# A change to a kernel

A Trainium2 kernel in raw Bass. Each change is traced through the code before it is run; then its result is given, and at the end why.

## The inputs

From the reference program:

~~~python
kernel_name = 'mk_adj_resnorm_d1_adj_r2_b0c785'
_drawn_inputs = setup_inputs
def setup_inputs(seed: int=0):
    np.random.seed(seed)
    _w = jnp.asarray
    def _rec_inputs():
        import jax
        import jax.numpy as jnp
        _gk = jax.random.key(seed)
        x = -0.0005207 + 1.001 * jax.random.normal(jax.random.fold_in(_gk, 1), (4096, 128), jnp.float32)
        _a = jax.random.bernoulli(jax.random.fold_in(_gk, 2), 0.00390625, (4096, 4096))
        _a = jnp.logical_or(_a, jnp.swapaxes(_a, -1, -2))
        _a = jnp.logical_or(_a, jnp.eye(4096, dtype=bool))
        adj = _a.astype(jnp.int32)
        return (x, adj)
    x, adj = _rec_inputs()
    def _L0_gnn_setup():
        import jax, jax.numpy as jnp
        import numpy as np
        N = 4096
        IN_CH = 128
        HID = 128
        NEG_INF = -1000000000.0
        key = jax.random.key(seed)
        ks = jax.random.split(key, 7)
        inlayer = jax.random.normal(ks[0], (N, IN_CH), dtype=jnp.float32)
        adj_mat = jax.random.randint(ks[1], (N, N), 0, 2, dtype=jnp.int32)
        s0 = (6.0 / (IN_CH + HID)) ** 0.5
        s1 = (6.0 / (HID + 1)) ** 0.5
        W = jax.random.uniform(ks[2], (HID, IN_CH), jnp.float32, -s0, s0)
        w1 = jax.random.uniform(ks[3], (1, HID), jnp.float32, -s1, s1)
        b1 = jax.random.uniform(ks[4], (1,), jnp.float32, -s1, s1)
        w2 = jax.random.uniform(ks[5], (1, HID), jnp.float32, -s1, s1)
        b2 = jax.random.uniform(ks[6], (1,), jnp.float32, -s1, s1)
        return {'inlayer': inlayer, 'adj_mat': adj_mat, 'W': W, 'w1': w1, 'b1': b1, 'w2': w2, 'b2': b2}
    _L0_gnn_all = _L0_gnn_setup()
    _L0_gnn_in = {k: v for k, v in _L0_gnn_all.items() if k in ('W', 'w1', 'b1', 'w2', 'b2')}
    del _L0_gnn_all
    return {'x': x, 'adj': adj, 'L0_gnn_W': _L0_gnn_in['W'], 'L0_gnn_w1': _L0_gnn_in['w1'], 'L0_gnn_b1': _L0_gnn_in['b1'], 'L0_gnn_w2': _L0_gnn_in['w2'], 'L0_gnn_b2': _L0_gnn_in['b2']}
def setup_inputs(seed=0):
    import zlib
    import numpy as np
    out = dict(_drawn_inputs(seed))
    spreads = {}
    factors = {}
    for name, (base, spread) in spreads.items():
        noise = np.random.default_rng([zlib.crc32(name.encode()), seed]).standard_normal(out[name].shape)
        drawn = base * np.exp(spread * noise) if base else spread * noise
        out[name] = jnp.asarray(drawn.astype(out[name].dtype))
    for name, factor in factors.items():
        out[name] = (out[name] * factor).astype(out[name].dtype)
    return out
~~~

## The kernel

This version passes the check below. Parts that the changes do not touch are left out, as marked.

~~~python
from contextlib import ExitStack
import concourse.bass as bass
from concourse import mybir
ALU = mybir.AluOpType
ACT = mybir.ActivationFunctionType
F32 = mybir.dt.float32
F16 = mybir.dt.float16
BF16 = mybir.dt.bfloat16
FP8 = mybir.dt.float8e5
I32 = mybir.dt.int32
U32 = mybir.dt.uint32
I8 = mybir.dt.int8
AX_X = mybir.AxisListType.X
P = 128
SQ = 32
NEG_SLOPE = 0.01
NEG_INF = 1.0e9
EPS = 1.0e-5
SCALE = 64.0
LOW = 2048.0
TINY = 2.0 ** -60
F2_SPAN = 13.8
F_ABS = 31.0
X_MAX = 510.0
X_MIN = 0.25
EDGE = -68.0
MINUS = 0x3C3C3C3C
PLUS = 0x80808080
def gat_kernel(nc, x, adj, W, w1, b1, w2, b2, out):
    N, D = x.shape
    NT = N // P
    QT = 4
    NQ = NT // QT
    A = P // SQ
    JA = N // A
    NK = JA // SQ
    KB = 4
    NB = NK // KB
    G = P // SQ
    DV = D + 1
    BCH = 4
    CN = NK // BCH
    NXB = NK // KB
    TB = G * JA
# ... lines 45 to 49 left out
    with ExitStack() as ctx:
        def sb(name, shape, dt):
            return ctx.enter_context(nc.sbuf_tensor(name, shape, dt))
        def sem(name):
            return ctx.enter_context(nc.semaphore(name))
        nat = sb("nat", [P, QT, TB], I32)
        mn = sb("mn", [P, 2, TB], I8)
        sgn = sb("sgn", [P, QT, TB], I8)
        msk = sb("msk", [P, QT, 2, TB], I8)
# ... lines 59 to 66 left out
        ybuf = post.rearrange("p s m c d -> p (s m c d)")[:, 0:NK * D].rearrange("p (h n d) -> p h n d", h=BCH, n=CN)
        mn_w = [mn[:, i].bitcast(U32) for i in range(2)]
        sgn_w = [sgn[:, i].bitcast(U32) for i in range(QT)]
        turned = [msk[:, i, 1].bitcast(U32) for i in range(QT)]
# ... lines 71 to 99 left out
        be = sb("be", [P, NK], F32)
# ... lines 101 to 121 left out
        ps = ctx.enter_context(nc.psum_tensor("ps", [P, 8, 512], F32))
        STAT_BANK = (3, 7)
        FIRST = 2
# ... lines 125 to 131 left out
        xn_in = sem("xn_in")
        nat_in = [sem(f"nat_in{i}") for i in range(QT)]
        ident_zero = sem("ident_zero")
        same_step = sem("same_step")
# ... lines 136 to 168 left out
        ea_ready = sem("ea_ready")
        y_act = sem("y_act")
        y_ready = [sem(f"y_ready{m}") for m in range(2)]
        hi_ready = [sem(f"hi_ready{m}") for m in range(2)]
        table_ready = [sem(f"table_ready{m}") for m in range(2)]
# ... lines 174 to 176 left out
        sign_ready = sem("sign_ready")
        cast_done = sem("cast_done")
        comb_done = sem("comb_done")
        turn_done = sem("turn_done")
        plus_ready = sem("plus_ready")
        minus_made = sem("minus_made")
# ... lines 183 to 217 left out
        def xl_chunk(h):
            return xl.rearrange("p (n d) -> p n d", n=NK)[:, h * CN:(h + 1) * CN, :]
        EARLY = 4
        AHEAD = 3
        block = ctx.enter_context(nc.Block())
        def fast(eng):
            eng.wait_ge(flag_ready, 1)
            return eng.value_load(flag[0:1, 0:1], min_val=0, max_val=1)
        def apart(eng):
            eng.sem_inc(steps_begun[eng.engine], 1)
        def load_x(eng, a, h):
            bs = slice(h * NB // BCH, (h + 1) * NB // BCH)
            eng.dma_start(xl[a * SQ:(a + 1) * SQ, :].rearrange("r (b n) -> r b n", b=NB)[:, bs],
                          x_cols[a][:, bs]).then_inc(xl_in[h], 16)
        def load_part(eng, t, c, a):
            dst = nat[a * SQ:(a + 1) * SQ, c, :].rearrange("s (g c) -> s g c", g=G)
            eng.dma_start(dst, adj_v[t, a]).then_inc(nat_in[c], 16)
        def store_last(eng, c, w, g):
            eng.dma_start(out_g[NQ - 1, g][:, c:c + w],
                          post[g * SQ:(g + 1) * SQ, 1, 0, c:c + w, 0:D]).then_inc(last_stored, 16)
        @block.sync
        def _(sp):
            def load_near(t, c):
                for a in range(A // 2):
                    load_part(sp, t, c, a)
            def load_tile(q, c):
                sp.wait_ge(cast_done, QT * q + c - QT + 1)
                apart(sp)
                load_near(QT * q + c, c)
# ... lines 247 to 256 left out
                def load_quad(q, first=0):
                    for c in range(first, QT):
                        load_tile(q, c)
# ... lines 260 to 262 left out
                with sp.Fori(2, NQ // 2) as turn:
                    load_quad(2 * turn)
                    load_quad(2 * turn + 1)
                sp.wait_ge(out_ready, NQ - 1)
                for g in range(G):
                    sp.dma_start(out_g[NQ - 2, g], ybt[g * SQ:(g + 1) * SQ, 0]).then_inc(last_stored, 16)
                for i, (c, w) in enumerate(((0, 2), (2, 1))):
                    sp.wait_ge(last_ready, i + 1)
                    for g in range(G):
                        store_last(sp, c, w, g)
                sp.wait_ge(tile_ready, 1)
                for g in range(G // 2):
                    store_last(sp, QT - 1, 1, g)
                sp.wait_ge(out_stored[0], 16 * G * (NQ // 2 - 1))
                sp.wait_ge(out_stored[1], 16 * G * (NQ // 2 - 1))
                sp.wait_ge(last_stored, 16 * G * 4)
            with sp.Else():
                for c in range(QT):
                    sp.wait_ge(nat_in[c], 16 * A * (2 if c < AHEAD else 1))
                sp.wait_ge(cast_done, EARLY)
                with sp.Fori(0, NQ) as q:
                    for c in range(QT):
                        for g in range(G):
                            sp.dma_start(nat[g * SQ:(g + 1) * SQ, 0, :], adj_g[QT * q + c, g]).then_inc(g_adj_in, 16)
                        sp.wait_ge(g_out_ready, QT * q + c + 1)
                        apart(sp)
                        for g in range(G):
                            sp.dma_start(out_g[q, g][:, c],
                                         ybt[g * SQ:(g + 1) * SQ, 1, 0, :]).then_inc(g_stored, 16)
                        sp.wait_ge(g_stored, 16 * G * (QT * q + c + 1))
                        apart(sp)
            sp.nop()
        @block.gpsimd
        def _(pool):
            pool.memset(ident[:, :], 0.0).then_inc(ident_zero, 1)
            pool.memset(ones[:, :], 1.0)
            pool.wait_ge(ident_zero, 1)
            pool.affine_select(out=ident[:, :], in_=ident[:, :], compare_op=ALU.not_equal, fill=1.0,
                               base=0, pattern=[[-1, P]], channel_multiplier=1).then_inc(consts_ready, 1)
            pool.memset(same[:, :], 1.0).then_inc(same_step, 1)
            pool.memset(mhalf[:, :], -0.5)
            pool.memset(xeps[:, D:DV], LOW * TINY)
            pool.wait_ge(same_step, 1)
            pool.affine_select(out=same[:, :], in_=same[:, :], compare_op=ALU.is_ge, fill=0.0, base=0,
                               pattern=[[-SQ, A], [0, SQ]], channel_multiplier=1).then_inc(same_step, 1)
            pool.wait_ge(same_step, 2)
            pool.affine_select(out=same[:, :], in_=same[:, :], compare_op=ALU.is_ge, fill=0.0, base=SQ - 1,
                               pattern=[[SQ, A], [0, SQ]], channel_multiplier=-1).then_inc(consts_ready, 1)
            pool.wait_ge(f1_made, 2)
            pool.wait_ge(cast_done, 2)
            for g in range(G):
                pool.dma_start(xn[g * SQ:(g + 1) * SQ, :, :], x_g[g]).then_inc(xn_in, 16)
            pool.wait_ge(f1n_ready, G)
            pool.wait_ge(gst_ready, 2)
            pool.tensor_scalar(gsum[:, :], f1n[:, :], gst[:, 0:1], None, ALU.add).then_inc(row_step, 1)
            pool.tensor_scalar(ea[:, 1, :], f1n[:, :], NEG_SLOPE, None, ALU.mult).then_inc(row_step, 1)
            pool.wait_ge(row_step, 2)
            pool.tensor_scalar(mrow[:, :], gsum[:, :], 0.0, NEG_SLOPE, ALU.min, ALU.mult).then_inc(row_step, 1)
            pool.tensor_scalar(ea[:, 0, :], gsum[:, :], 0.0, None, ALU.max).then_inc(row_step, 1)
            pool.wait_ge(row_step, 4)
            pool.tensor_tensor(mrow[:, :], mrow[:, :], ea[:, 0, :], ALU.add).then_inc(row_step, 1)
            pool.wait_ge(row_step, 5)
            pool.tensor_tensor(ea[:, 0, :], gsum[:, :], mrow[:, :], ALU.subtract)
            pool.tensor_tensor(ea[:, 1, :], ea[:, 1, :], mrow[:, :], ALU.subtract).then_inc(ea_ready, 1)
            pool.tensor_tensor(rng[:, 0:1], gst[:, 0:1], gst[:, 1:2], ALU.add).then_inc(rng_step, 1)
            pool.tensor_scalar(rng[:, 1:2], gst[:, 0:1], gst[:, 1:2], None, ALU.max).then_inc(rng_step, 1)
            pool.wait_ge(rng_step, 2)
            pool.tensor_tensor(rng[:, 1:2], rng[:, 1:2], gst[:, 2:3], ALU.add).then_inc(rng_step, 1)
            pool.tensor_scalar(rng[:, 0:1], rng[:, 0:1], F2_SPAN, None, ALU.is_le).then_inc(rng_step, 1)
            pool.tensor_scalar(rng[:, 2:3], gst[:, 3:4], X_MAX ** 2, None, ALU.is_le).then_inc(rng_step, 1)
            pool.tensor_scalar(rng[:, 3:4], gst[:, 3:4], X_MIN ** 2 * NK * D, None, ALU.is_ge).then_inc(rng_step, 1)
            pool.wait_ge(rng_step, 6)
            pool.tensor_scalar(rng[:, 1:2], rng[:, 1:2], F_ABS, None, ALU.is_le).then_inc(rng_step, 1)
            pool.tensor_tensor(rng[:, 2:3], rng[:, 2:3], rng[:, 3:4], ALU.mult).then_inc(rng_step, 1)
            pool.wait_ge(rng_step, 8)
            pool.tensor_tensor(rng[:, 0:1], rng[:, 0:1], rng[:, 1:2], ALU.mult).then_inc(rng_step, 1)
            pool.wait_ge(rng_step, 9)
            pool.tensor_scalar(flag[:, :], rng[:, 0:1], rng[:, 2:3], None, ALU.mult).then_inc(flag_ready, 1)
            go = fast(pool)
            with pool.If(go):
                def rows(q, s):
                    pool.wait_ge(mv_ready, q + 1)
                    apart(pool)
                    pool.tensor_scalar(nmr[:, s], mv[:, s, :, 0], -1.0, None, ALU.mult)
                    pool.tensor_scalar(vpe[:, :], mv[:, s, :, 1], EPS, None, ALU.add).then_inc(pool_step, 1)
                    pool.wait_ge(pool_step, 2 * q + 1)
                    pool.tensor_tensor(rstd[:, s], vpe[:, :], mhalf[:, :], ALU.pow).then_inc(pool_step, 1)
                    pool.wait_ge(pool_step, 2 * q + 2)
                    pool.tensor_tensor(nmr[:, s], nmr[:, s], rstd[:, s], ALU.mult).then_inc(rstd_ready, 1)
                def store(q, s):
                    pool.wait_ge(out_ready, q + 1)
                    apart(pool)
                    for g in range(G):
                        pool.dma_start(out_g[q, g], ybt[g * SQ:(g + 1) * SQ, s]).then_inc(out_stored[s], 16)
                rows(0, 0)
                with pool.Fori(1, NQ // 2) as turn:
                    store(2 * turn - 2, 0)
                    rows(2 * turn - 1, 1)
                    store(2 * turn - 1, 1)
                    rows(2 * turn, 0)
                for i, (c, w) in enumerate(((0, 2), (2, 1), (3, 1))):
# ... lines 364 to 366 left out
                    if c < QT - 1:
                        pool.tensor_scalar(nmr_l[:, c:c + w], mv[:, 1, c:c + w, 0], -1.0, None,
                                           ALU.mult).then_inc(last_scale_step, 1)
                        pool.wait_ge(last_scale_step, 2 * i + 1)
                        pool.wait_ge(last_rstd_ready, i + 1)
                        pool.tensor_tensor(nmr_l[:, c:c + w], nmr_l[:, c:c + w], rstd_l[:, c:c + w],
                                           ALU.mult).then_inc(last_scale_step, 1)
            with pool.Else():
                with pool.Fori(0, NT) as t:
# ... lines 376 to 382 left out
        def _(act):
# ... lines 384 to 386 left out
            act.dma_start(brow[:, 1:2], b2.partition_broadcast(1)).then_inc(brow_in, 16)
            for h in range(BCH):
                for a in range(A // 2, A):
                    load_x(act, a, h)
                if h == 1:
                    act.wait_ge(consts_ready, 1)
                    act.activation(ac[:, 0, 0:1], ones[:, 0:1], ACT.Copy)
            def load_far(t, c):
                for a in range(A // 2, A):
                    load_part(act, t, c, a)
            def signs(t, c, between=None):
                for g in range(G):
                    ins = act.activation(sgn[:, c, g * JA:(g + 1) * JA], f2b[:, :], ACT.Sign,
                                         bias=nf1l[:, bass.ds(G * t + g, 1)], scale=-1.0)
                    if g == 1 and between:
                        between()
                ins.then_inc(sign_ready, 1)
            def xT_out(b):
                act.wait_ge(x_turned, b + 1)
                act.activation(xT[:, b * 512:(b + 1) * 512], ps[:, 4 + b % 2, :], ACT.Copy,
                               accum_out=xt8[:, b:b + 1]).then_inc(xT_ready, 1)
            def square(h):
                act.wait_ge(xl_in[h], 16 * A)
                if h:
                    act.wait_ge(squares_ready, h)
                act.activation(junk[:, :], xl[:, h * CN * D:(h + 1) * CN * D], ACT.Square,
                               accum_out=squares[:, h:h + 1]).then_inc(squares_ready, 1)
            def scales(m, src):
                act.wait_ge(exp_ready, 2 - m)
                act.activation(cs[:, m, :], src[:, :], ACT.Copy, scale=SCALE * LOW).then_inc(cs_ready[m], 1)
                act.activation(btv[m][:, :, D], src[:, :], ACT.Copy, scale=SCALE).then_inc(den_hi[m], 1)
            def scale_act(h):
                act.wait_ge(cs_ready[0], 1)
                act.wait_ge(table_ready[1], h + 1)
                for i in range(CN):
                    ins = act.activation(ybuf[:, h, i], xl_chunk(h)[:, i], ACT.Copy,
                                         scale=cs[:, 0, h * CN + i:h * CN + i + 1])
                ins.then_inc(y_act, 1)
            def rows_out():
                act.wait_ge(nf1_made, 2)
                for g in range(G):
                    rows = slice(g * SQ, (g + 1) * SQ)
                    act.activation(f1n[rows, :], ps[rows, 6, 128:256].rearrange("p (t g) -> p t g", g=G)[:, :, g],
                                   ACT.Copy, scale=-1.0).then_inc(f1n_ready, 1)
                act.activation(nf1l[:, FIRST * KB:], ps[:, 6, 128 + FIRST * KB:256], ACT.Copy).then_inc(nf1l_ready, 1)
                act.wait_ge(xsum_made, 1)
                act.activation(xeps[:, 0:D], ps[:, 0, 0:D], ACT.Copy, scale=LOW * TINY / N).then_inc(xeps_ready, 1)
            def split_x(m, h):
                if m == 0 and h < 2:
                    act.wait_ge(y_act, h + 1)
                elif m == 0:
                    act.wait_ge(y_ready[0], h - 1)
                else:
                    act.wait_ge(y_ready[1], h + 1)
                act.activation(btv[m][:, h * CN:(h + 1) * CN, 0:D], ybuf[:, h], ACT.Copy,
                               scale=1.0 / LOW).then_inc(hi_ready[m], 1)
            xT_out(0)
            load_far(0, 0)
            xT_out(1)
            square(0)
            load_far(1, 1)
            xT_out(2)
            square(1)
            load_far(2, 2)
            xT_out(3)
            act.wait_ge(f2l_ready, 4)
            act.activation(de[:, :], f2l[:, :], ACT.Exp, scale=NEG_SLOPE).then_inc(exp_ready, 1)
            scales(1, de)
            square(2)
            xT_out(4)
            act.wait_ge(f2b_ready, 1)
            act.wait_ge(nf1l_ready, 1)
            signs(0, 0, between=lambda: xT_out(5))
            load_far(3, 3)
            split_x(1, 0)
            xT_out(6)
            act.wait_ge(nF2_ready, 1)
            act.activation(be[:, :], f2l[:, :], ACT.Exp, bias=nF2[:, 0:1]).then_inc(exp_ready, 1)
            scales(0, be)
            split_x(1, 1)
            act.wait_ge(cast_done, 1)
            load_far(QT, 0)
            xT_out(7)
            split_x(1, 2)
            signs(1, 1, between=lambda: split_x(1, 3))
            square(3)
            rows_out()
            scale_act(0)
            split_x(0, 0)
            act.wait_ge(cast_done, 2)
            load_far(QT + 1, 1)
            scale_act(1)
            split_x(0, 1)
            split_x(0, 2)
            split_x(0, 3)
            act.wait_ge(nf1l_ready, 2)
            signs(2, 2)
            def next_tile():
                act.wait_ge(cast_done, 3)
                load_far(QT + 2, 2)
            signs(3, 3, between=next_tile)
            act.wait_ge(ea_ready, 1)
            act.activation(ac[:, :, :], ea[:, :, :], ACT.Exp).then_inc(rows_ready, 1)
            act.wait_ge(rows_ready, 1)
            act.activation(ac[:, 0, :], ac[:, 0, :], ACT.Copy, scale=0.5).then_inc(rows_ready, 1)
            go = fast(act)
            with act.If(go):
                def ahead(q, c, n, loaded=False):
                    t, slot = QT * q + c + n, (c + n) % QT
                    act.wait_ge(comb_done, t - QT + 1)
                    if not loaded:
                        load_far(t, slot)
                    signs(t, slot)
                def evacuate(q, s, c):
                    act.wait_ge(sums_made, QT * q + c + 1)
                    if c == 0 and not (isinstance(q, int) and q < 2):
                        act.wait_ge(total_ready, q - 1)
                    for m in range(2):
                        ins = act.activation(post[:, s, m, c, :], ps[:, 2 * c + m, 0:2 * DV], ACT.Copy,
                                             scale=ac[:, m, bass.ds(QT * q + c, 1)])
                    ins.then_inc(sums_out, 1)
                def normalise(q, s):
                    act.wait_ge(rstd_ready, q + 1)
                    for c in range(QT):
                        ins = act.activation(ybt[:, s, c, :], ybt[:, s, c, :], ACT.Identity,
                                             bias=nmr[:, s, c:c + 1], scale=rstd[:, s, c:c + 1])
                    ins.then_inc(out_ready, 1)
                LEAD = 6
                def quad(q, s, leads=(LEAD,) * QT):
                    for c in range(QT):
                        if c < len(leads):
                            ahead(q, c, leads[c])
                        evacuate(q, s, c)
                        if c == 3 and not (isinstance(q, int) and q < 1):
                            normalise(q - 1, 1 - s)
                act.wait_ge(rows_ready, 2)
                ahead(0, 0, 4, True)
                evacuate(0, 0, 0)
                ahead(0, 1, 4, True)
                evacuate(0, 0, 1)
# ... lines 527 to 537 left out
                def evacuate_minus(c):
                    t = NT - QT + c
                    act.wait_ge(minus_made, t - EARLY + 1)
                    act.activation(post[:, 1, 1, c, :], ps[:, 2 * c + 1, 0:2 * DV], ACT.Copy,
                                   scale=ac[:, 1, t:t + 1]).then_inc(sums_out, 1)
                def normalise_last(i, c, w):
                    act.wait_ge(last_scale_step, 2 * (i + 1))
                    for k in range(c, c + w):
                        rows = post[:, 1, 0, k, 0:D]
                        ins = act.activation(rows, rows, ACT.Identity, bias=nmr_l[:, k:k + 1],
                                             scale=rstd_l[:, k:k + 1])
                    ins.then_inc(last_ready, 1)
# ... lines 550 to 567 left out
        def _(dve):
            def f2_products(i, n0, n1):
                w = n1 - n0
                dve.wait_ge(xl_in[n0 // CN], 16 * A)
                dve.tensor_tensor(xv.rearrange("p (n d) -> p n d", n=NK)[:, n0:n1, :],
                                  xl.rearrange("p (n d) -> p n d", n=NK)[:, n0:n1, :],
                                  vsb[:, None, 0:D].to_broadcast([P, w, D]), ALU.mult).then_inc(xv_ready, 1)
                dve.wait_ge(xv_ready, i + 1)
                dve.tensor_reduce(f2raw[:, n0:n1], xv.rearrange("p (n d) -> p n d", n=NK)[:, n0:n1, :], AX_X,
                                  ALU.add).then_inc(f2raw_ready, 1)
            def f2_biased(src, n0, n1):
                dve.tensor_scalar(f2l[:, n0:n1], src, b12[:, 1:2], None, ALU.add).then_inc(f2l_ready, 1)
            def f2_rows():
                dve.transpose(f2b.rearrange("p (b r k) -> p b k r", r=SQ, k=KB),
                              f2l.rearrange("p (b k o) -> p b k o", k=KB, o=1).to_broadcast([P, NB, KB, SQ])
                              ).then_inc(f2b_ready, 1)
            def spread_f1(part, n0, n1, bank, at):
                w = n1 - n0
                dve.wait_ge(f1_made, part + 1)
                dve.scalar_tensor_tensor(out=f1s[:, :, n0:n1],
                                         in0=ps[:, bank, None, at:at + w].to_broadcast([P, A, w]),
                                         scalar=b12[:, 0:1],
                                         in1=same.rearrange("p (a s) -> p a s", a=A)[:, :, 0:1].to_broadcast([P, A, w]),
                                         op0=ALU.add, op1=ALU.mult).then_inc(f1s_ready, 1)
            def stat_max(j, c0, c1):
                w = c1 - c0
                dve.wait_ge(stat_turned, j + 1)
                dve.tensor_reduce(stmax[0:w, j:j + 1], ps[0:w, STAT_BANK[j], P:2 * P], AX_X,
                                  ALU.max).then_inc(stmax_ready, 1)
                dve.wait_ge(stmax_ready, j + 1)
                dve.tensor_scalar(stdiag[0:w, c0:c1], ident[0:w, 0:w], stmax[0:w, j:j + 1], None,
                                  ALU.mult).then_inc(diag_ready, 1)
            def stat_out(j, c0, c1):
                dve.wait_ge(gst_made, j + 1)
                dve.tensor_copy(gst[:, c0:c1], ps[:, STAT_BANK[j], 64 + c0:64 + c1]).then_inc(gst_ready, 1)
                dve.wait_ge(gst_ready, j + 1)
            def scale_x(m, h):
                part = slice(h * CN, (h + 1) * CN)
                dve.tensor_tensor(ybuf[:, h], xl_chunk(h), cs[:, m, part, None].to_broadcast([P, CN, D]),
                                  ALU.mult).then_inc(y_ready[m], 1)
            def low_x(m, h):
                part = slice(h * CN, (h + 1) * CN)
                dve.wait_ge(hi_ready[m], h + 1)
                dve.scalar_tensor_tensor(out=btv[m][:, part, DV:DV + D], in0=btv[m][:, part, 0:D], scalar=-LOW,
                                         in1=ybuf[:, h], op0=ALU.mult, op1=ALU.add).then_inc(table_ready[m], 1)
            def low_den(m):
                dve.wait_ge(den_hi[m], 1)
                dve.scalar_tensor_tensor(out=btv[m][:, :, DV + D], in0=btv[m][:, :, D], scalar=-LOW, in1=cs[:, m, :],
                                         op0=ALU.mult, op1=ALU.add).then_inc(den_ready[m], 1)
            def cast(t, c, q):
                dve.wait_ge(nat_in[c], 16 * A * (q + 1))
                dve.tensor_scalar(mn[:, c % 2], nat[:, c], 0, EDGE, ALU.is_gt, ALU.mult).then_inc(cast_done, 1)
            def combine(t, c):
                dve.wait_ge(cast_done, t + 1)
                dve.wait_ge(sign_ready, t + 1)
                dve.scalar_tensor_tensor(out=mn_w[c % 2], in0=sgn_w[c], scalar=MINUS, in1=mn_w[c % 2],
                                         op0=ALU.bitwise_xor, op1=ALU.bitwise_and).then_inc(comb_done, 1)
            def turn(t, c):
                dve.wait_ge(comb_done, t + 1)
                if not (isinstance(t, int) and t < QT):
                    dve.wait_ge(sums_made, t - QT + 1)
                dve.transpose(turned[c].rearrange("p (b g s) -> p g b s", b=NB, g=G),
                              mn_w[c % 2].rearrange("p (g b r) -> p g b r", g=G, b=NB)).then_inc(turn_done, 1)
            def plus(t, c):
                dve.wait_ge(turn_done, t + 1)
                dve.tensor_scalar(plus_w[c], turned[c], PLUS, 1, ALU.bitwise_and,
                                  ALU.logical_shift_right).then_inc(plus_ready, 1)
            dve.wait_ge(consts_ready, 1)
            dve.tensor_reduce(pick[:, :], ident.rearrange("p (a r) -> p r a", a=A), AX_X,
                              ALU.add).then_inc(pick_ready, 1)
            dve.wait_ge(pick_ready, 1)
            dve.tensor_scalar(alike.rearrange("p (c s) -> p c s", c=A), pick[:, None, :].to_broadcast([P, A, SQ]),
                              -1.0, None, ALU.mult).then_inc(alike_ready, 1)
            dve.wait_ge(w12_made, 1)
            dve.tensor_copy(w12[:, :], ps[:, 7, 256:258]).then_inc(w12_ready, 1)
            dve.wait_ge(v_made, 1)
            dve.tensor_copy(vsb[:, :], ps[:, 6, 0:D + 4]).then_inc(vsb_ready, 1)
            dve.wait_ge(vsb_ready, 1)
            f2_products(0, KB, 2 * KB)
            f2_products(1, 3 * KB, 4 * KB)
            f2_products(2, 2 * CN, 3 * CN)
            dve.wait_ge(f1_made, 1)
            f2_biased(ps[:, 0, F2_AT[0]:F2_AT[0] + KB], 0, KB)
            dve.wait_ge(f2raw_ready, 1)
            f2_biased(f2raw[:, KB:2 * KB], KB, 2 * KB)
            dve.wait_ge(consts_ready, 2)
            spread_f1(0, 0, FIRST * KB, 0, 0)
            f2_products(3, 3 * CN, 4 * CN)
            dve.wait_ge(f2_made, 1)
            f2_biased(ps[:, 7, F2_AT[1]:F2_AT[1] + KB], 2 * KB, 3 * KB)
            dve.wait_ge(f2raw_ready, 4)
            f2_biased(f2raw[:, 3 * KB:], 3 * KB, NK)
            dve.wait_ge(f2l_ready, 4)
            dve.tensor_reduce(stat[:, 0:1], f2l[:, :], AX_X, ALU.max)
            dve.tensor_reduce(stat[:, 1:2], f2l[:, :], AX_X, ALU.min, negate=True).then_inc(stat_ready, 1)
            f2_rows()
            dve.wait_ge(nf1_made, 1)
            dve.tensor_copy(nf1l[:, 0:FIRST * KB], ps[:, 6, 384:384 + FIRST * KB]).then_inc(nf1l_ready, 1)
            dve.wait_ge(cs_ready[1], 1)
            scale_x(1, 0)
            stat_max(0, 0, 2)
            scale_x(1, 1)
            stat_out(0, 0, 2)
            dve.tensor_scalar(nF2[:, :], gst[:, 0:1], -1.0, None, ALU.mult).then_inc(nF2_ready, 1)
            cast(0, 0, 0)
            low_den(1)
            combine(0, 0)
            low_x(1, 0)
            turn(0, 0)
            scale_x(1, 2)
            low_x(1, 1)
            scale_x(1, 3)
            low_x(1, 2)
            spread_f1(1, FIRST * KB, NK, 7, 0)
            dve.wait_ge(xT_ready, NB)
            dve.tensor_reduce(xt1[:, :], xt8[:, :], AX_X, ALU.add).then_inc(xt1_ready, 1)
            low_x(1, 3)
            cast(1, 1, 0)
            combine(1, 1)
            dve.wait_ge(f1n_ready, G)
            dve.tensor_reduce(stat[:, 2:3], f1n[:, :], AX_X, ALU.max, apply_absolute_value=True)
            dve.wait_ge(squares_ready, BCH)
            dve.tensor_reduce(stat[:, 3:4], squares[:, :], AX_X, ALU.add).then_inc(stat_ready, 1)
            turn(1, 1)
            dve.wait_ge(cs_ready[0], 1)
            low_den(0)
            scale_x(0, 2)
            stat_max(1, 2, 4)
            scale_x(0, 3)
            plus(0, 0)
            low_x(0, 0)
            plus(1, 1)
            stat_out(1, 2, 4)
            low_x(0, 1)
            low_x(0, 2)
            low_x(0, 3)
            cast(2, 2, 0)
            combine(2, 2)
            dve.wait_ge(y_act, 2)
            turn(2, 2)
            plus(2, 2)
            cast(3, 3, 0)
            combine(3, 3)
            dve.wait_ge(y_ready[0], 2)
            turn(3, 3)
            plus(3, 3)
            go = fast(dve)
            with dve.If(go):
                def pair(u, q, h):
                    for t, c in [(2 * u + i, 2 * h + i) for i in range(2)]:
                        cast(t, c, q)
                        combine(t, c)
                        turn(t, c)
                        plus(t, c)
                def moments(q, s):
                    if isinstance(q, int) and q == 0:
                        dve.wait_ge(xn_in, 16 * G)
                        dve.wait_ge(xeps_ready, 1)
                    dve.wait_ge(sums_out, QT * (q + 1))
                    dve.tensor_tensor(post[:, s, 0], post[:, s, 0], post[:, s, 1], ALU.add).then_inc(sums_added, 1)
                    dve.wait_ge(sums_added, q + 1)
                    dve.tensor_tensor(post[:, s, 1, :, 0:DV], post[:, s, 0, :, DV:2 * DV],
                                      xeps[:, None, :].to_broadcast([P, QT, DV]), ALU.add).then_inc(low_lifted, 1)
                    dve.wait_ge(low_lifted, q + 1)
                    dve.scalar_tensor_tensor(out=ntot[:, :, :], in0=post[:, s, 1, :, 0:DV], scalar=1.0 / LOW,
                                             in1=post[:, s, 0, :, 0:DV], op0=ALU.mult,
                                             op1=ALU.add).then_inc(total_ready, 1)
                    dve.wait_ge(total_ready, q + 1)
                    dve.reciprocal(rec[:, :], ntot[:, :, D]).then_inc(rec_ready, 1)
                    dve.wait_ge(rec_ready, q + 1)
                    if not (isinstance(q, int) and q < 2):
                        dve.wait_ge(out_stored[s], 8 * G * (q - s))
                    apart(dve)
                    for c in range(QT):
                        dve.scalar_tensor_tensor(out=ybt[:, s, c, :], in0=ntot[:, c, 0:D], scalar=rec[:, c:c + 1],
                                                 in1=xn[:, bass.ds(QT * q + c, 1), :].rearrange("p o d -> p (o d)"),
                                                 op0=ALU.mult, op1=ALU.add).then_inc(y_done, 1)
                    dve.wait_ge(y_done, QT * (q + 1))
                    for c in range(QT):
                        dve.bn_stats(bns[:, s, c, :], ybt[:, s, c, :]).then_inc(bn_step, 1)
                    dve.wait_ge(bn_step, QT * (q + 1))
                    apart(dve)
                    for c in range(QT):
                        ins = dve.bn_aggr(mv[:, s, c, :], bns[:, s, c, :])
                    ins.then_inc(mv_ready, 1)
                def quad(q, s):
                    pair(2 * q, q, 0)
                    moments(q - 2, s)
                    pair(2 * q + 1, q, 1)
                pair(2, 1, 0)
                pair(3, 1, 1)
                quad(2, 0)
# ... lines 760 to 765 left out
                def step(ins):
                    nonlocal steps
                    steps += 1
                    ins.then_inc(last_step, 1)
                def finish(c, w):
                    total, rows = post[:, s, 1, c:c + w, DV:2 * DV], post[:, s, 0, c:c + w, 0:D]
                    step(dve.scalar_tensor_tensor(out=total, in0=low_part(c, w), scalar=1.0 / LOW,
                                                  in1=post[:, s, 0, c:c + w, 0:DV], op0=ALU.mult, op1=ALU.add))
                    dve.wait_ge(last_step, steps)
                    step(dve.reciprocal(rec_l[:, c:c + w], total[:, :, D]))
                    dve.wait_ge(last_step, steps)
                    for i in range(w):
                        step(dve.scalar_tensor_tensor(out=rows[:, i], in0=total[:, i, 0:D],
                                                      scalar=rec_l[:, c + i:c + i + 1], in1=xn[:, QT * q + c + i, :],
                                                      op0=ALU.mult, op1=ALU.add))
                    dve.wait_ge(last_step, steps)
                    for i in range(w):
# ... lines 783 to 789 left out
                def low_part(c, w):
                    return post[:, s, 1, c:c + w, 0:DV] if c == 0 else post[:, s, 0, c:c + w, DV:2 * DV]
                def lift(c):
                    dve.wait_ge(sums_out, QT * q + c + 1)
                    low = post[:, s, 1, c, DV:2 * DV]
                    step(dve.tensor_tensor(low, low, xeps[:, :], ALU.add))
                def join(c):
                    t = QT * q + c
                    dve.wait_ge(sums_made, t + 1)
                    dve.wait_ge(last_step, steps)
                    step(dve.scalar_tensor_tensor(out=post[:, s, 0, c], in0=ps[:, 2 * c, 0:2 * DV],
                                                  scalar=ac[:, 0, t:t + 1], in1=post[:, s, 1, c], op0=ALU.mult,
                                                  op1=ALU.add))
                    dve.wait_ge(last_step, steps)
# ... lines 804 to 820 left out
                dve.tensor_scalar(rows, rows, mv[:, s, QT - 1, 0:1], rstd_l[:, QT - 1:QT], ALU.subtract,
                                  ALU.mult).then_inc(tile_ready, 1)
            with dve.Else():
                f2r = bt[:, 0].bitcast(F32)[:, 0:N]
# ... lines 825 to 835 left out
                STEPS = 7
                with dve.Fori(0, NT) as t:
                    dve.tensor_scalar(z, f2r, f1n[:, bass.ds(t, 1)], None, ALU.add).then_inc(g_step, 1)
                    dve.wait_ge(g_step, STEPS * t + 1)
                    dve.scalar_tensor_tensor(out=z, in0=z, scalar=NEG_SLOPE, in1=z, op0=ALU.mult,
                                             op1=ALU.max).then_inc(g_step, 1)
                    dve.wait_ge(g_adj_in, 16 * G * (t + 1))
                    dve.tensor_scalar(s_nat.rearrange("p (t g s) -> p t g s", g=G, s=SQ),
                                      nat[:, 0, :].rearrange("p (t s g) -> p t g s", g=G, s=SQ), 0, 1.0,
                                      ALU.is_gt, ALU.subtract).then_inc(g_step, 1)
                    dve.wait_ge(g_step, STEPS * t + 3)
                    dve.scalar_tensor_tensor(out=s_nat, in0=s_nat, scalar=NEG_INF, in1=z, op0=ALU.mult,
                                             op1=ALU.add).then_inc(g_step, 1)
                    dve.wait_ge(g_step, STEPS * t + 4)
# ... lines 850 to 856 left out
                    dve.scalar_tensor_tensor(out=ybt[:, 0, 0, :], in0=ps[:, 2, 0:D], scalar=rec[:, 0:1],
                                             in1=xn[:, bass.ds(t, 1), :].rearrange("p o d -> p (o d)"),
                                             op0=ALU.mult, op1=ALU.add).then_inc(g_step, 1)
                    dve.wait_ge(g_step, STEPS * t + 6)
                    dve.bn_stats(bns[:, 0, 0, :], ybt[:, 0, 0, :]).then_inc(g_step, 1)
# ... lines 862 to 866 left out
                    dve.tensor_scalar(ybt[:, 1, 0, :], ybt[:, 0, 0, :], mv[:, 0, 0, 0:1], rstd[:, 0, 0:1],
                                      ALU.subtract, ALU.mult).then_inc(g_out_ready, 1)
            dve.nop()
        @block.tensor
        def _(pe):
            def turn_stats(j, c0, c1):
                pe.wait_ge(stat_ready, j + 1)
                pe.transpose(ps[0:c1 - c0, STAT_BANK[j], P:2 * P], stat[:, c0:c1],
                             ident[:, :]).then_inc(stat_turned, 1)
            def widen_stats(j, c0, c1):
                pe.wait_ge(diag_ready, j + 1)
                pe.matmul(ps[:, STAT_BANK[j], 64 + c0:64 + c1], ones[0:c1 - c0, :], stdiag[0:c1 - c0, c0:c1],
                          start=True, stop=True).then_inc(gst_made, 1)
            def turn_x(b):
                pe.wait_ge(xl_in[b // 2], 16 * A)
                if b >= 2:
                    pe.wait_ge(xT_ready, b - 1)
                for k in range(KB):
                    n = b * KB + k
                    ins = pe.transpose(ps[:, 4 + b % 2, k * P:(k + 1) * P], xl[:, n * D:(n + 1) * D], ident[:, :])
                ins.then_inc(x_turned, 1)
            def f1_columns(b):
                pe.wait_ge(xT_ready, b + 1)
                bank, n0, apart_by = (0, 0, F2_AT[0]) if b < FIRST else (7, FIRST * KB, F2_AT[1])
                for k in range(KB):
                    n = b * KB + k
                    if b in F2_PE:
                        to, v = ps[:, bank, n - n0:n - n0 + apart_by + 1:apart_by], vsb[:, D:D + 2]
                    else:
                        to, v = ps[:, bank, n - n0:n - n0 + 1], vsb[:, D:D + 1]
                    ins = pe.matmul(to, xT[:, n * P:(n + 1) * P], v, start=True, stop=True)
                if b == F2_PE[-1]:
                    ins.then_inc(f2_made, 1)
                if b in (FIRST - 1, NB - 1):
                    ins.then_inc(f1_made, 1)
            pe.wait_ge(consts_ready, 1)
            pe.wait_ge(w12_in, 32)
            pe.transpose(ps[:, 7, 256:258], wrow[:, :], ident[0:2, 0:2]).then_inc(w12_made, 1)
            pe.wait_ge(w12_ready, 1)
            pe.wait_ge(w_in, 16)
            pe.matmul(ps[:, 6, 0:D], w12[:, 1:2].to_broadcast([P, P]), wsb[:, :], start=True, stop=True)
            pe.matmul(ps[:, 6, D:D + 2], wsb[:, :], w12[:, :], start=True, stop=True)
            pe.wait_ge(brow_in, 32)
            pe.matmul(ps[:, 6, D + 2:D + 4], ones[0:1, :], brow[:, :], start=True, stop=True).then_inc(v_made, 1)
            turn_x(0)
            turn_x(1)
            pe.wait_ge(vsb_ready, 1)
            f1_columns(0)
            turn_x(2)
            f1_columns(1)
            f1_columns(2)
            turn_x(3)
            pe.wait_ge(alike_ready, 1)
            pe.wait_ge(f1s_ready, 1)
            pe.matmul(ps[:, 6, 384:384 + FIRST * KB], alike[:, :], f1s[:, 0, 0:FIRST * KB], start=True,
                      stop=True).then_inc(nf1_made, 1)
            turn_x(4)
            turn_stats(0, 0, 2)
            f1_columns(3)
            widen_stats(0, 0, 2)
            turn_x(5)
            f1_columns(4)
            turn_x(6)
            f1_columns(5)
            turn_x(7)
            f1_columns(6)
            f1_columns(7)
            def edge_sums(c, m, n0=0, n1=NK):
                for n in range(n0, n1):
                    ins = pe.matmul(ps[:, 2 * c + m, 0:2 * DV], mask_f[c][m][:, n // KB, n % KB, :], btv[m][:, n, :],
                                    start=(n == 0), stop=(n == NK - 1))
                return ins
            def chunk_sums(t, m, h):
                pe.wait_ge(table_ready[m], h + 1)
                return edge_sums(t, m, h * CN, (h + 1) * CN)
            def plus_sums(h, tiles):
                for t in tiles:
                    pe.wait_ge(plus_ready, t + 1)
                    ins = chunk_sums(t, 0, h)
                    if h == BCH - 1:
                        ins.then_inc(sums_made, 1)
            pe.wait_ge(turn_done, 1)
            pe.wait_ge(den_ready[1], 1)
            chunk_sums(0, 1, 0)
            chunk_sums(0, 1, 1)
            pe.wait_ge(f1s_ready, 2)
            pe.wait_ge(nf1l_ready, 1)
            pe.matmul(ps[:, 6, 128:256], alike[:, :], f1s.rearrange("p a n -> p (a n)"), start=True,
                      stop=True).then_inc(nf1_made, 1)
            pe.wait_ge(xt1_ready, 1)
            pe.matmul(ps[:, 0, 0:D], xt1[:, 0:1].to_broadcast([P, P]), ident[:, :], start=True,
                      stop=True).then_inc(xsum_made, 1)
            chunk_sums(0, 1, 2)
            chunk_sums(0, 1, 3)
            turn_stats(1, 2, 4)
            pe.wait_ge(gst_ready, 1)
            pe.wait_ge(turn_done, 2)
            edge_sums(1, 1, 0, NK // 2)
            widen_stats(1, 2, 4)
            edge_sums(1, 1, NK // 2, NK)
            pe.wait_ge(den_ready[0], 1)
            pe.wait_ge(xeps_ready, 1)
            for h in range(BCH):
                plus_sums(h, range(2))
            pe.wait_ge(xT_ready, NB)
            pe.wait_ge(turn_done, 3)
            edge_sums(2, 1)
            for h in range(BCH):
                plus_sums(h, [2])
            pe.wait_ge(gst_ready, 2)
            pe.wait_ge(nf1l_ready, 2)
            pe.wait_ge(turn_done, 4)
            edge_sums(3, 1)
            for h in range(BCH):
                plus_sums(h, [3])
            go = fast(pe)
            with pe.If(go):
                def tile(t, c):
                    pe.wait_ge(sums_out, t - QT + 1)
                    pe.wait_ge(turn_done, t + 1)
                    apart(pe)
                    edge_sums(c, 1).then_inc(minus_made, 1)
                    pe.wait_ge(plus_ready, t + 1)
                    apart(pe)
                    edge_sums(c, 0).then_inc(sums_made, 1)
# ... lines 992 to 1020 left out
_INS = ["x", "adj", "L0_gnn_W", "L0_gnn_w1", "L0_gnn_b1", "L0_gnn_w2", "L0_gnn_b2"]
def kernel(**inputs):
# ... lines 1023 to 1027 left out
    for name in _INS:
        a = np.ascontiguousarray(inputs[name])
        arrays[f"in_{name}"] = a
        args.append(nc.dram_tensor(f"in_{name}", a.shape, mybir.dt.from_np(a.dtype), kind="ExternalInput").ap())
    out = nc.dram_tensor("out", inputs["x"].shape, F32, kind="ExternalOutput").ap()
# ... lines 1033 to 1036 left out
~~~

## The check

Each version is built for the chip and then run in the instruction-level simulator with its race detector on. The run must end, and the outputs must be finite and agree with the reference within bounds. A version can fail by a data race, a semaphore race, a deadlock, NaN or inf, wrong values, a read of memory that it has not written, or a refusal by the build. The simulator fills memory that was never written with NaN and refuses most reads of bytes that still belong to an earlier tile.

## Change 1, to the kernel above

~~~diff
--- before.py
+++ after.py
@@ -308,6 +308,8 @@
             pool.wait_ge(same_step, 2)
             pool.affine_select(out=same[:, :], in_=same[:, :], compare_op=ALU.is_ge, fill=0.0, base=SQ - 1,
                                pattern=[[SQ, A], [0, SQ]], channel_multiplier=-1).then_inc(consts_ready, 1)
+            pool.wait_ge(nat_in[1], 16 * A)
+            pool.tensor_scalar(mn[:, 1], nat[:, 1], 0, EDGE, ALU.is_gt, ALU.mult).then_inc(cast_done, 1)
             pool.wait_ge(f1_made, 2)
             pool.wait_ge(cast_done, 2)
             for g in range(G):
@@ -467,9 +469,9 @@
             act.wait_ge(cast_done, 1)
             load_far(QT, 0)
             xT_out(7)
+            square(3)
             split_x(1, 2)
             signs(1, 1, between=lambda: split_x(1, 3))
-            square(3)
             rows_out()
             scale_act(0)
             split_x(0, 0)
@@ -681,8 +683,8 @@
             spread_f1(1, FIRST * KB, NK, 7, 0)
             dve.wait_ge(xT_ready, NB)
             dve.tensor_reduce(xt1[:, :], xt8[:, :], AX_X, ALU.add).then_inc(xt1_ready, 1)
+            cast(1, 1, 0)
             low_x(1, 3)
-            cast(1, 1, 0)
             combine(1, 1)
             dve.wait_ge(f1n_ready, G)
             dve.tensor_reduce(stat[:, 2:3], f1n[:, :], AX_X, ALU.max, apply_absolute_value=True)
@@ -923,8 +925,8 @@
             turn_x(4)
             turn_stats(0, 0, 2)
             f1_columns(3)
+            turn_x(5)
             widen_stats(0, 0, 2)
-            turn_x(5)
             f1_columns(4)
             turn_x(6)
             f1_columns(5)
~~~

### Trace

1. The diff, in order.
   - Pool: after the second `consts_ready` increment, adds `pool.wait_ge(nat_in[1], 16 * A)` and a `tensor_scalar` writing `mn[:, 1]` from `nat[:, 1]`, with `cast_done` +1.
   - Act: `square(3)` moves ahead of `split_x(1, 2)` and `signs(1, 1, ...)`; touches `xl`, `junk`, `squares`, `squares_ready`.
   - Vector: `cast(1, 1, 0)` moves ahead of `low_x(1, 3)`; it is kept.
   - Tensor: `turn_x(5)` moves ahead of `widen_stats(0, 0, 2)`; PSUM bank 5, bank 3, `x_turned`, `gst_made`.

2. Pool hunk: does the new cast replace the Vector one? `cast(1, 1, 0)` still issues `dve.tensor_scalar(mn[:, c % 2], nat[:, c], 0, EDGE, ...).then_inc(cast_done, 1)` with c=1, so `mn[:, 1]` is written twice for tile 1: once by Pool, once by Vector. The operands are SBUF int32 in and int8 out, and both engines get the same immediates, so the values agree.

3. Counting `cast_done`. In the passing code tile t's cast brings it to t+1: Vector casts 0, 1, 2, 3 give 1, 2, 3, 4. After the change there are five increments in that stretch: one from Pool and four from Vector. Pool's arrives when `nat_in[1]` reaches 64 (A=4, 16*4=64), with no wait relating it to Vector's `cast(0, 0, 0)`. The first loads of `nat[:, 1]` come early; the far half is `load_far(1, 1)` on act after `square(0)`. Sync's near loads are in left-out lines.

4. Who waits on it? `act.wait_ge(cast_done, 1)` precedes `load_far(QT, 0)`, which overwrites `nat[64:128, 0]` by DMA. With the new increment, value 1 may come from Pool's cast of slot 1 while Vector's cast of slot 0 has not read `nat[:, 0]`. Is there another order? Act before this wait does `split_x(1, 1)`, which waits `y_ready[1]` at 2. That is `scale_x(1, 1)`, before `stat_out(0, 0, 2)`, `nF2` and `cast(0, 0, 0)`. Act also waits `nF2_ready`, the Vector instruction just before the cast. So nothing on act covers `cast(0, 0, 0)`. The wait can now be met by either increment.

5. The other waits. `combine(0, 0)` on Vector waits `cast_done` >= 1: Pool's increment can meet it while the Vector cast of `mn[:, 0]` is unfinished. The Trainium skill's VectorE page says a same-engine read-after-write is not safe without a semaphore, so `mn_w[0]` may be read stale. On sync, `load_tile(q, c)` waits `QT * q + c - QT + 1`; for q=1, c=0 that is 1, the near half of the same slot. All these values can be met one cast early.

6. Later counts: `combine(1, 1)` waits 2, met by Pool plus cast 0, without Vector's second write to `mn[:, 1]`; the bitwise combine then overlaps that write. `act.wait_ge(cast_done, 2)` before `load_far(QT + 1, 1)` similarly may pass before Vector's `cast(1, 1, 0)` has read `nat[:, 1]`. From then on the count is permanently one ahead: `cast_done` = t+2 after tile t, so every `wait_ge(cast_done, t + 1)` in the loop passes before its own cast.

7. Two writers to `mn[:, 1]`: Pool's write and Vector's `cast(1, 1, 0)` have no wait between them; Vector waits only `nat_in[1]`. That is an unordered write pair as well. Pool is probably finished long before in time, but only semaphore edges order the two.

8. Can Pool's new wait hang? `nat_in[1]` depends on act's `load_far(1, 1)`, which follows `xT_out(1)` and `square(0)`; those need `consts_ready`, given before the new wait. Pool's later `xn` load and flag chain come after. No cycle appears.

9. Act hunk: `square(3)` waits `xl_in[3]` and `squares_ready` 3, given by `square(2)` earlier on act; its output `junk` is ordered by that wait if the left-out aliasing permits. Nothing later feeds it, so no cycle. Whether `junk` overlays other storage lies in left-out lines.

10. Vector hunk: `cast(1, 1, 0)` before `low_x(1, 3)` writes `mn[:, 1]`, unused until `combine(1, 1)`. `nat_in[1]` does not depend on `low_x(1, 3)`. Closed.

11. Tensor hunk: `turn_x(5)` waits `xT_ready` >= 4, i.e. `xT_out(3)`, which act issues before its `f2l_ready` wait. It therefore does not need `widen_stats`. Bank 5 was evacuated by that `xT_out(3)`. `widen_stats` writes bank 3, still before `stat_out`. Closed.

12. Weighing: the moves appear harmless. The added Pool cast leaves `cast_done` with two unordered incrementers, so waits at 1 and 2 can be met by different increments. This is present on every schedule, and the detector is expected to report it at the first such increment or wait. The unordered `mn[:, 1]` writes and the overlaps from the early counts are the rival, a data race, met later in time than the first ambiguous wait at 1. The forecast is a semaphore race.

Verdict before the run: it fails with a semaphore race (chance of passing: 3 in 100).

### Result

The version failed with a semaphore race.

~~~text
SemaphoreRace: Pool (I-510) increments semaphore 163:cast_done from 1 to 2 and is not ordered after SP (I-70)'s wait for it >= 1, which can be met by DVE (I-1547) (incremented it to 1) and also by this update: on hardware the wait may pass after either.
~~~

## Trying a fix

Steps 3 and 4 found it: Pool's I-510 takes cast_done from 1 to 2 without order after SP I-70's wait or DVE I-1547. Steps 5 to 7 name its companions. Pool's cast must follow cast 0 and be tile 1's only cast; deleting Vector's duplicate preserves the count.

~~~diff
--- before.py
+++ after.py
@@ -309,4 +309,5 @@
             pool.affine_select(out=same[:, :], in_=same[:, :], compare_op=ALU.is_ge, fill=0.0, base=SQ - 1,
                                pattern=[[SQ, A], [0, SQ]], channel_multiplier=-1).then_inc(consts_ready, 1)
+            pool.wait_ge(cast_done, 1)
             pool.wait_ge(nat_in[1], 16 * A)
             pool.tensor_scalar(mn[:, 1], nat[:, 1], 0, EDGE, ALU.is_gt, ALU.mult).then_inc(cast_done, 1)
@@ -684,5 +685,4 @@
             dve.wait_ge(xT_ready, NB)
             dve.tensor_reduce(xt1[:, :], xt8[:, :], AX_X, ALU.add).then_inc(xt1_ready, 1)
-            cast(1, 1, 0)
             low_x(1, 3)
             combine(1, 1)
~~~

Pool's increment now follows cast 0, which every wait at 1 counts. combine(1, 1) waits for 2 before cast 2, so increments stay ordered and each cast counts once. Reloads of slot 1 also wait for 2. Cast 0 needs only Pool's earlier constants, so no cycle appears. The risk is that the xn gate at 2 no longer proves later Vector work done, should a left-out overlay need it; moved square(3) also rests on a left-out junk. Chance of passing: 81 in 100.

The patched version passed the check.

The pass confirms the repair in the simulator; the patched version was not run on a chip. It cures the fault: Pool casts tile 1 after Vector's cast 0, once. It gives up any overlap of those two casts, and the Vector cast's move falls away. `pool.wait_ge(cast_done, 2)` before the `xn` loads now follows Pool's own increment. No run tested the `square(3)` or `turn_x(5)` move alone.

## Why change 1 failed

For a wait for at least a count, an increment that it did not count is safe when ordered after the wait or after the increments that the wait counted; Pool's was ordered after neither. Before the change, the printed increments came from Vector alone, in program order.

By the code a chip could be harmed: the wait at 1 can release DMA writes into `nat[:, 0]` before tile 0 is cast.

The trace in hindsight. Steps 3 to 5 decided it; their counts hold: 16*4=64, five increments for four tiles, sync's threshold 1.

Step 5's "`mn_w[0]` may be read stale" is weakly supported: `low_den(1)` stands between `cast(0, 0, 0)` and `combine(0, 0)`, and the Trainium skill's VectorE page says that one intervening op removed that staleness in its measurement. Step 6's "the bitwise combine then overlaps that write" has the same gap, with `low_x(1, 3)` between.

Step 7's two writers of `mn[:, 1]` are gone from the patched version, which drops Vector's `cast(1, 1, 0)`. It keeps the moved `square(3)` and `turn_x(5)` and passed, so the check found no fault in them there; what `junk` overlays in step 9 is still not shown. Step 11's counts hold against the printed code. Steps 3 and 9 touched left-out lines.

To carry over. When an increment of a counting semaphore is added on a second engine, check, for each wait that does not count it, that it is ordered after that wait or after the increments which that wait counts. Where it takes over an item from another engine, check also that the old increment for that item was removed, so the count still matches every waiter's arithmetic.
